# A change to a kernel

A Trainium2 kernel in raw Bass. Each change is traced through the code before it is run; then its result is given, and at the end why.

## The inputs

From the reference program:

~~~python
kernel_name = 'mk_flamingo_gated_d2_seqx_r8_9a874c'
~~~

The reference program's inputs, by name, type and shape:

~~~text
x: float32 [16, 64, 256]
ctx_512: float32 [16, 64, 64]
g_xattn: float32 [2]
g_ffn: float32 [2]
L0_ffn_wq_gate: int32 [704, 256]
L0_ffn_s_gate: float32 [704]
L0_ffn_wq_up: int32 [704, 256]
L0_ffn_s_up: float32 [704]
L0_ffn_wq_down: int32 [256, 704]
L0_ffn_s_down: float32 [256]
L1_xattn_Wc: float32 [256, 256]
L1_xattn_bc: float32 [256]
L1_ffn_gate_w: float32 [32, 256]
L1_ffn_w_gate_proj: float32 [32, 96, 256]
L1_ffn_w_up_proj: float32 [32, 96, 256]
L1_ffn_w_down_proj: float32 [32, 256, 96]
~~~

## The kernel

This version passes the check below. Parts that the changes do not touch are left out, as marked.

~~~python
from contextlib import ExitStack
import concourse.bass as bass
from concourse import mybir
ALU = mybir.AluOpType
ACT = mybir.ActivationFunctionType
AX = mybir.AxisListType
F32 = mybir.dt.float32
F32R = mybir.dt.float32r
I32 = mybir.dt.int32
P = 128
DM = 256
KC = DM // P
TT = 8
TOK = TT * P
HT = TT // 2
BATCH = 16
SEQ = 64
KEYS = 64
G = 4
BLK = 512
EXPERTS = 32
INNER = 96
TOPK = 8
EPQ = 4
CPQ = EPQ * INNER // P
QUADS = EXPERTS // EPQ
WPACK = 3 * DM
# ... lines 28 to 31 left out
MC = EXPERTS * INNER // P
NEG = -3.0e38
VW = 72
VPAD = 80
RING = 3
SLOTS = 6
WRAW = 3
QP = 4
QT = TT // QP
QTOK = TOK // QP
PASS = tuple((q * F0, (q + 1) * F0) for q in range(QP)) + tuple((QP * F0 + h * MC, QP * F0 + (h + 1) * MC)
                                                              for h in range(2))
MOE0 = QP * F0
STEPS = MOE0 + 2 * MC
LOADS = F0 + 2 * MC
GB, UB, MASK = 0, 1, 7
# ... lines 48 to 54 stand in the diff
BESIDE = {0: (((0, 15),), ((0, 16),)), 1: (((0, 17),), ()), 2: (((0, 18),), ((0, 19),)), 3: (((0, 20),), ()),
          4: (((0, 21),), ()), 5: (((0, 22),), ()),
          6: (((0, 23),), ((0, 24),)), 7: (((0, 25),), ()), 8: (((0, 26),), ((0, 27),)), 9: (((0, 28),), ()),
          10: (((0, 29),), ()), 11: (((0, 30),), ()),
          12: (((0, 31),), ((0, 32),)), 13: (((0, 33),), ((0, 34),)), 14: (((1, 0),), ((0, 35),)),
          15: (((1, 1),), ((1, 2), (0, 36))), 16: (((1, 3),), ((1, 4), (0, 37))),
          17: (((1, 5),), ((1, 6), (0, 38))), 18: (((1, 7),), ((1, 8),)), 19: (((1, 9),), ((1, 10),)),
          20: (((1, 11),), ()), 21: (((1, 12),), ()), 22: (((1, 13),), ((1, 14),))}
BESIDE.update({s: ((), ((2, s - 28),)) for s in range(28, 45)})
START = {14: 0, 27: 1}
ROUTED = (22, 44)
BACK_AT = {7: 0, 13: 1, 19: 2, 25: 3}
# ... lines 67 to 74 left out
def pass_of(s):
    return next(p for p, (a, b) in enumerate(PASS) if a <= s < b)
def first(s):
    return s == PASS[pass_of(s)][0]
def last(s):
    return s + 1 == PASS[pass_of(s)][1]
def tokens(p):
    return slice(p * QTOK, (p + 1) * QTOK) if p < QP else slice((p - QP) * BLK, (p - QP + 1) * BLK)
def tiles(p):
    return range(p * QT, (p + 1) * QT) if p < QP else range((p - QP) * HT, (p - QP + 1) * HT)
def backs(p):
    return p * QT if p < QP else TT + (p - QP) * HT
def width(s):
    return QTOK if s < MOE0 else BLK
def quad(s):
    return (s - PASS[pass_of(s)][0]) // CPQ
class Chain:
    def __init__(self, eng, sem):
        self.eng, self.sem, self.n = eng, sem, 0
# ... lines 94 to 97 left out
    def wait(self, value=None):
# ... lines 99 to 102 left out
class Attention:
    def __init__(self, layer, kv_heads, vbd, sb, sem):
        self.layer, self.hk = layer, kv_heads
        self.d = DM // G // kv_heads
# ... lines 107 to 134 left out
        self.x_done = sem(n + "x_done")
# ... lines 136 to 149 left out
    def values_of(self, pair, b):
        at = (pair * BATCH + b) * VW
        return self.vbd[:, at:at + VW]
# ... lines 153 to 173 left out
    def x_bank(self, t):
        if self.layer == 0:
            return DB[0][0] if t < X_TWO else MB
# ... lines 177 to 181 left out
class Feed:
    def __init__(self, sem):
        n = "f_"
        self.w_loaded = [sem(n + f"w_loaded{i}") for i in range(WRAW)]
        self.wf_ready = sem(n + "wf_ready")
        self.wh_ready = sem(n + "wh_ready")
        self.w_split = sem(n + "w_split")
        self.g_done = sem(n + "g_done")
        self.u_done = sem(n + "u_done")
        self.s_ready = sem(n + "s_ready")
        self.sg_done = sem(n + "sg_done")
        self.m_done = sem(n + "m_done")
        self.h_full = sem(n + "h_full")
# ... lines 195 to 203 stand in the diff
        self.gw_split = sem("r_gw_split")
        self.logits_done = sem("r_logits_done")
        self.d_ready = sem("r_d_ready")
        self.e_ready = sem("r_e_ready")
        self.w_ready = sem("r_w_ready")
        self.wt_done = sem("r_wt_done")
        self.wt_hi = sem("r_wt_hi")
        self.wt_lo = sem("r_wt_lo")
        self.wt_zero = sem("r_wt_zero")
        self.sel_loaded = sem("r_sel_loaded")
        self.sel_ready = sem("r_sel_ready")
        self.spread_done = sem("r_spread_done")
        self.chain = sem("r_chain")
def build(nc, x_in, ctx_t, ctx_in, g_xattn, g_ffn, w0, s_gate, s_up, s_down, wc_t, bc, gate_t, w1, ident_in,
          kmask0, kmask1, sel_in, out):
    with ExitStack() as stack:
        def sb(name, shape, dt=F32):
            return stack.enter_context(nc.sbuf_tensor(name, shape, dt))
        def sem(name):
            return stack.enter_context(nc.semaphore(name))
# ... lines 224 to 226 left out
        A = [Attention(0, 8, vbd0, sb, sem), Attention(1, 4, vbd1, sb, sem)]
        F = Feed(sem)
        R = Route(sem)
        x = sb("x", [P, TT, DM])
        ident = sb("ident", [P, P])
        ctx_k = sb("ctx_k", [P, BATCH, KEYS])
        kh = sb("kh", [P, BATCH, KEYS], F32R)
        kl = sb("kl", [P, BATCH, KEYS])
        ctx_v = sb("ctx_v", [P, BATCH, 64])
        tg = sb("tg", [P, 4])
        sg = sb("sg", [P, F0])
# ... lines 238 to 245 stand in the diff
        gwh = sb("gwh", [P, KC, EXPERTS], F32R)
        gwl = sb("gwl", [P, KC, EXPERTS], F32R)
        neghalf = sb("neghalf", [P, TT])
        one = sb("one", [P, 1])
        stats = sb("stats", [P, TT, 6])
        mv = sb("mv", [P, TT, 2])
        ve = sb("ve", [P, TT])
        rstd = sb("rstd", [P, TT])
        nmr = sb("nmr", [P, TT])
        xn = sb("xn", [P, DM])
# ... lines 256 to 260 left out
        xm = sb("xm", [P, DM])
        xb = sb("xb", [P, 2, DM])
# ... lines 263 to 269 left out
        yt = sb("yt", [P, 2, DM])
        yts = sb("yts", [P, KC, P])
        xh = sb("xh", [P, KC, TOK], F32R)
        xl = sb("xl", [P, KC, TOK], F32R)
# ... lines 274 to 276 left out
        wh = sb("wh", [P, SLOTS, WPACK], F32R)
        wl = sb("wl", [P, SLOTS, WPACK], F32R)
# ... lines 279 to 281 left out
        hh = sb("hh", [P, 2, BLK], F32R)
        hl = sb("hl", [P, 2, BLK], F32R)
        ot = sb("ot", [P, KC, BLK])
# ... lines 285 to 289 left out
        sel_raw = ot[:].rearrange("p k n -> p (k n)")
        sel = sb("sel", [P, QUADS * P], F32R)
        wts = sb("wts", [P, 2, BLK], F32R)
        bank = [stack.enter_context(nc.psum_tensor(f"bank{i}", [P, 512], F32)) for i in range(8)]
# ... lines 294 to 297 left out
        i_loaded = sem("i_loaded")
        g_loaded = sem("g_loaded")
        w_const = sem("w_const")
        neg_ready = sem("neg_ready")
        tanh_ready = sem("tanh_ready")
        kh_ready = sem("kh_ready")
        kl_ready = sem("kl_ready")
        v_zeroed = [sem("v_zeroed0"), sem("v_zeroed1")]
        k0_ready = sem("k0_ready")
# ... lines 307 to 313 stand in the diff
            b = slice(2 * t, 2 * t + 2)
            shape = [P, 2, a.hk, KEYS]
            part = kh[:].bitcast(F32) if r == 0 else kl[:]
            slot = (a.layer * TT + t) % RING
            return ops.tensor_tensor(kbd[:, slot, r, :, 0:a.ns].rearrange("p b (h t) -> p b h t", t=KEYS),
                                     part[:, b, :].unsqueeze(2).to_broadcast(shape),
                                     a.kmask[:].unsqueeze(1).unsqueeze(3).to_broadcast(shape), ALU.mult
                                     ).then_inc(ready, 1)
        def value_ones(eng, ops, a):
            for e in range(2):
                ops.memset(a.diagonal(slice(64 * e, 64 * e + 64), 64 + e, 2, 1), 1.0).then_inc(a.ones_ready, 1)
                eng.wait_ge(a.ones_ready, e + 1)
        @block.sync
        def _(sp):
# ... lines 328 to 334 left out
            sp.dma_start(ident[:], ident_in).then_inc(i_loaded, 16)
# ... lines 336 to 338 left out
            for dst, src in ((tg[:, 0:2], g_xattn), (tg[:, 2:4], g_ffn)):
                sp.dma_start(dst, src.rearrange("(a n) -> a n", a=1).to_broadcast([P, 2])).then_inc(g_loaded, 16)
            for half in range(2):
                sp.dma_start(ctx_v[64 * half:64 * half + 64], ctx_in.rearrange("b t d -> t b d")
                             ).then_inc(v_loaded, 16)
            def load(i):
                if i >= WRAW:
                    sp.wait_ge(F.wf_ready if i - WRAW < F0 else F.w_split, i - WRAW + 1)
                dst, src = (wrawi, w0[i:i + 1]) if i < F0 else (wraw, w1[(i - F0) % MC:(i - F0) % MC + 1])
# ... lines 348 to 354 stand in the diff
                sp.dma_start(dst, src).then_inc(w_const, 16)
            sp.dma_start(sel_raw, sel_in).then_inc(R.sel_loaded, 16)
            def store(t0, t1):
                for t in range(t0, t1):
                    sp.wait_ge(F.x_done, TT + t + 1)
                    sp.dma_start(out_v[:, t, :], x[:, t, :]).then_inc(stored, 16)
            for i in range(2, LOADS):
                if i == LOADS - MC + 12:
                    store(0, HT)
# ... lines 364 to 367 left out
        def _(pool):
            ops = nc.gpsimd
            def power(a, t0, t1):
                pool.wait_ge(a.var_ready, t1)
                ops.tensor_scalar(ve[:, t0:t1].unsqueeze(2), mv[:, t0:t1, 1:2], EPS, None, ALU.add
                                  ).then_inc(a.eps_ready, t1 - t0)
                pool.wait_ge(a.eps_ready, t1)
                ops.tensor_tensor(rstd[:, t0:t1], ve[:, t0:t1], neghalf[:, 0:t1 - t0], ALU.pow
                                  ).then_inc(a.pow_ready, t1 - t0)
                pool.wait_ge(a.pow_ready, t1)
                for t in range(t0, t1):
                    ops.tensor_scalar(nmr[:, t:t + 1], mv[:, t, 0:1], rstd[:, t:t + 1], -1.0, ALU.mult, ALU.mult
                                      ).then_inc(a.rstd_ready, 1)
            def power2(a, t):
# ... lines 382 to 386 left out
                ops.tensor_scalar(ve2[:], mv2[:, 1:2], EPS, None, ALU.add).then_inc(a.eps2_ready, 1)
# ... lines 388 to 390 left out
                ops.tensor_scalar(nmr2[:], mv2[:, 0:1], rstd2[:], -1.0, ALU.mult, ALU.mult
                                  ).then_inc(a.rstd2_ready, 1)
            def q_split(a, t):
                src = xn[:].rearrange("p (g d) -> p g d", g=G)
# ... lines 395 to 399 left out
                ops.tensor_tensor(qs[:, :, 0, :], src, one[:].unsqueeze(2).to_broadcast([P, G, 64]), ALU.mult
                                  ).then_inc(a.qh_ready, 1)
                pool.wait_ge(a.qh_ready, t + 1)
                ops.tensor_tensor(qs[:, :, 1, :], src, qs[:, :, 0, :].bitcast(F32), ALU.subtract
# ... lines 404 to 413 left out
            def w_low(i):
                src = wf[:, i % 2, :] if i < F0 else wraw[:, i % WRAW, :]
                pool.wait_ge(F.wh_ready, i + 1)
                slot = (i if i < F0 else i - F0) % SLOTS
                ops.tensor_tensor(wl[:, slot, :], src, wh[:, slot, :].bitcast(F32), ALU.subtract
                                  ).then_inc(F.w_split, 1)
            def tick0(n):
# ... lines 421 to 433 left out
                if u == 2 and 0 <= t - 1 < TT:
                    pool.wait_ge(a.y_done, 2 * t)
                    ops.tensor_tensor(x[:, t - 1, :], x[:, t - 1, :], yt[:, (t - 1) % 2, :], ALU.add).then_inc(a.x_done, 1)
# ... lines 437 to 443 left out
                if n == 12:
                    pool.wait_ge(scales_ready, 1)
                    ops.tensor_tensor(suh[:], sgh[:], su[:], ALU.mult).then_inc(suh_ready, 1)
                if n >= 4 and (n - 4) % 3 == 0 and (n - 4) // 3 < F0:
                    w_low((n - 4) // 3)
            def tick1(h, i):
                a, (t, u), t0 = A[1], divmod(i, 2), h * HT
                for b in due("residual", h, i):
                    power2(a, b)
                if u == 0 and 0 <= t - 2 < HT:
                    b = t0 + t - 2
                    if b >= 2:
                        pool.wait_ge(a.x_done, b - 1)
                    ops.tensor_tensor(xb[:, b % 2, :], x[:, b, :], bcb[:], ALU.add).then_inc(a.xb_ready, 1)
                if u == 1 and t + 2 < HT:
                    q_split(a, t0 + t + 2)
                if u == 1 and t < HT and t0 + t + 2 < TT:
                    for r in range(2):
# ... lines 462 to 467 stand in the diff
            ops.memset(neghalf[:], -0.5).then_inc(neg_ready, 1)
            pool.wait_ge(kh_ready, 1)
            ops.tensor_tensor(kl[:, 0:4], ctx_k[:, 0:4], kh[:, 0:4].bitcast(F32), ALU.subtract).then_inc(kl_ready, 1)
            pool.wait_ge(neg_ready, 2)
            power(A[0], 0, 2)
            q_split(A[0], 0)
            q_split(A[0], 1)
            pool.wait_ge(kl_ready, 1)
            pool.wait_ge(m_loaded, 16)
            for r in range(2):
                key_part(A[0], 1, r)
            pool.wait_ge(v_zeroed[0], 2)
            value_ones(pool, ops, A[0])
            pool.wait_ge(kh_ready, 2)
            ops.tensor_tensor(kl[:, 4:8], ctx_k[:, 4:8], kh[:, 4:8].bitcast(F32), ALU.subtract).then_inc(kl_ready, 1)
            pool.wait_ge(kl_ready, 2)
            for n in range(ALONE + 1):
                tick0(n)
            for s in range(STEPS):
                if s in START:
# ... lines 488 to 493 stand in the diff
                    w_low(F0 + m)
                for k, n in beside(s, 1):
                    tick(k, n + 1)
                if s == 4:
                    ops.memset(wts[:].bitcast(F32), 0.0).then_inc(R.wt_zero, 1)
                if s == 6:
                    ops.memset(vbd1[:], 0.0).then_inc(v_zeroed[1], 1)
                    pool.wait_ge(v_zeroed[1], 1)
                    value_ones(pool, ops, A[1])
# ... lines 503 to 512 left out
        def _(act):
            def copy(dst, src, scale=1.0):
                return nc.scalar.activation(dst, src, ACT.Copy, scale=scale)
            def values(a):
                act.wait_ge(v_zeroed[a.layer], 2 - a.layer)
                for e in range(2):
                    half = slice(64 * e, 64 * e + 64)
                    copy(a.diagonal(half, e * a.d, 2 * a.d, a.d),
                         ctx_v[half].rearrange("p b (j r) -> p j b r", r=2 * a.d)[:, :, :, e * a.d:(e + 1) * a.d],
                         tg[half, 0:1] if a.layer == 0 else 1.0).then_inc(a.v_ready, 1)
            def q_copy(a, t):
# ... lines 524 to 528 left out
                copy(qt[:, t % 2], bank[a.m_bank(t)][:].rearrange("p (g b s) -> p b g s", b=2, s=SEQ)
# ... lines 530 to 538 left out
                                     bias=nmr[:, t:t + 1], scale=rstd[:, t:t + 1]).then_inc(a.xn_ready, 1)
            def next_apply(a, t):
                act.wait_ge(a.rstd2_ready, t + 1)
                if t:
                    act.wait_ge(a.xt_done, t)
                elif a.layer == 1:
                    act.wait_ge(A[0].xt_done, TT)
                nc.scalar.activation(xm[:], x[:, t, :], ACT.Identity, bias=nmr2[:], scale=rstd2[:]
                                     ).then_inc(a.xm_ready, 1)
            def scales():
# ... lines 549 to 555 stand in the diff
                if n >= 2:
                    act.wait_ge(a.pt_done, n - 1)
                elif a.layer == 1:
                    act.wait_ge(A[0].pt_done, A[0].total)
                nc.scalar.activation(pt[:, n % 2, :], dt_[:, n % 2, :], ACT.Exp, scale=a.scale).then_inc(a.p_ready, 1)
            def pt_copy(a, n):
                act.wait_ge(a.pt_done, n + 1)
                if n >= 2:
                    act.wait_ge(a.av_done, n - 1)
                elif a.layer == 1:
                    act.wait_ge(A[0].av_done, A[0].total)
                for j in (0, 2):
                    copy(pts[:, n % 2, j:j + 2, :], bank[a.p_bank(n)][:, j * P:(j + 2) * P].rearrange(
                        "p (j c) -> p j c", c=P)).then_inc(a.pts_ready, 1)
            def yt_copy(t):
# ... lines 571 to 574 left out
                copy(yts[:], bank[a.m_bank(t)][:, 0:DM].rearrange("p (k c) -> p k c", c=P)).then_inc(a.yts_ready, 1)
            def x_high(a, t):
                act.wait_ge(a.xt_done, t + 1)
                if a.layer == 1:
                    act.wait_ge(F.u_done, PASS[t // QT][1])
                copy(xh[:, :, t * P:(t + 1) * P], bank[a.x_bank(t)][:, 0:DM].rearrange("p (k c) -> p k c", c=P)
# ... lines 581 to 587 left out
            def w_high(i):
                if i < F0:
                    act.wait_ge(F.wf_ready, i + 1)
                    src, slot = wf[:, i % 2, :], i
                else:
                    act.wait_ge(F.w_loaded[i % WRAW], 16 * (i // WRAW + 1))
                    act.wait_ge(F.dn_done, i + 1)
                    src, slot = wraw[:, i % WRAW, :], (i - F0) % SLOTS
                copy(wh[:, slot, :], src).then_inc(F.wh_ready, 1)
            def tick0(n):
# ... lines 598 to 616 left out
                if n == 12:
                    act.wait_ge(R.sel_loaded, 16)
                    copy(sel[:], sel_raw).then_inc(R.sel_ready, 1)
                if n == 27:
                    values(A[1])
            def tick1(h, i):
                a, (t, u), t0, n = A[1], divmod(i, 2), h * HT, h * HT * 2 + i
                if u == 1 and t + 1 < HT:
                    q_copy(a, t0 + t + 1)
# ... lines 626 to 635 left out
                if u == 0 and t + 2 < HT:
                    layer_norm(a, t0 + t + 2)
            def tick(k, n):
                tick0(n) if k == 0 else tick1(k - 1, n)
            def gate(s):
                c, w = s % F0, width(s)
                act.wait_ge(F.g_done, s + 1)
                if s >= 2:
                    act.wait_ge(F.sg_done, s - 1)
                nc.scalar.activation(s_t[:, s % 2, 0:w], bank[GB][:, 0:w], ACT.Tanh,
                                     scale=sgh[:, c:c + 1] if s < MOE0 else 0.5).then_inc(F.s_ready, 1)
            def round_h(s):
                w = width(s)
                if s < MOE0:
                    act.wait_ge(F.m_done, s + 1)
                else:
                    act.wait_ge(F.h_full, s - MOE0 + 1)
# ... lines 653 to 670 stand in the diff
            def route_high(h):
                act.wait_ge(R.wt_done, h + 1)
                act.wait_ge(R.wt_zero, 1)
                copy(wts[0:EXPERTS, h, :], bank[PB][0:EXPERTS, :]).then_inc(R.wt_hi, 1)
            act.wait_ge(k_loaded[0], 32)
            copy(kh[:, 0:4], ctx_k[:, 0:4]).then_inc(kh_ready, 1)
            layer_norm(A[0], 0)
            layer_norm(A[0], 1)
            q_copy(A[0], 0)
            act.wait_ge(g_loaded, 32)
            nc.scalar.activation(tg[:], tg[:], ACT.Tanh).then_inc(tanh_ready, 1)
# ... lines 682 to 686 left out
            copy(kh[:, 4:BATCH], ctx_k[:, 4:BATCH]).then_inc(kh_ready, 1)
            for n in range(1, ALONE + 1):
                tick0(n)
            act.wait_ge(scales_ready, 1)
            for s in range(STEPS):
                gate(s)
                if s - 1 in ROUTED:
                    route_exp(ROUTED.index(s - 1))
                if s in START:
                    tick1(START[s], 0)
                for k, n in beside(s, 0):
                    tick(k, n + 1)
                m = s - MOE0 + PREP
# ... lines 700 to 707 stand in the diff
                    route_high(ROUTED.index(s - 1))
                if s + 2 in START:
                    layer_norm(A[1], START[s + 2] * HT)
# ... lines 711 to 717 stand in the diff
            chains = [Chain(dve, a.chain) for a in A]
            routing = Chain(dve, R.chain)
            def ln_stats(a, t0, t1):
                c = chains[a.layer]
                for t in range(t0, t1):
                    done = c.mark(ops.bn_stats(stats[:, t, :], x[:, t, :]))
                c.wait(done)
                for t in range(t0, t1):
                    ops.bn_aggr(mv[:, t, :], stats[:, t, :]).then_inc(a.var_ready, 1)
            def maximum(a, n):
                dve.wait_ge(a.scored, n + 1)
                s = bank[a.s_bank(n)][:].rearrange("p (h t) -> p h t", t=KEYS)
                return chains[a.layer].mark(ops.reduce_max(mx[:, n % 2, :], s, AX.X))
            def shift(a, n, done):
# ... lines 732 to 736 left out
                ops.tensor_tensor(dt_[:, n % 2, :].rearrange("p (h t) -> p h t", t=KEYS),
                                  bank[a.s_bank(n)][:].rearrange("p (h t) -> p h t", t=KEYS),
                                  mx[:, n % 2, :].unsqueeze(2).to_broadcast([P, 8, KEYS]), ALU.subtract
                                  ).then_inc(a.sub_done, 1)
            def normalise(a, t, b2):
                c, q = chains[a.layer], 2 * t + b2
                dve.wait_ge(a.av_done, a.units // 2 * (q + 1))
                o = bank[a.v_bank(q)][:, 0:2 * P].rearrange("p (i c) -> p i c", c=P)
                rs = rc[:, b2, 0:2 * a.hk].rearrange("p (i h) -> p i h", i=2)
                c.link(ops.reciprocal(rs, o[:, :, 64:64 + a.hk]))
                if b2 == 0 and t >= 2:
                    dve.wait_ge(a.x_done if a.layer == 0 else a.yt_done, t - 1)
                elif b2 == 0 and a.layer == 1:
                    dve.wait_ge(A[0].x_done, TT - 1 + t)
                for g2 in range(2):
                    pi, po = slice(64 * g2, 64 * g2 + 64), slice(64 * b2, 64 * b2 + 64)
                    done = ops.tensor_tensor(
                        yt[po, t % 2].rearrange("p (h i g d) -> p i h g d", h=a.hk, i=2, g=2)[:, :, :, g2, :],
                        o[pi, :, 0:64].rearrange("p i (h d) -> p i h d", d=a.d),
                        rs[pi].unsqueeze(3).to_broadcast([64, 2, a.hk, a.d]), ALU.mult)
                done.then_inc(a.y_done, 1)
            def residual(t):
# ... lines 759 to 761 left out
                ops.scalar_tensor_tensor(x[:, t, :], bank[a.m_bank(t)][:, 0:DM], tg[:, 1:2], xb[:, t % 2, :],
                                         ALU.mult, ALU.add).then_inc(a.x_done, 1)
            def next_stats(a, t):
                c = chains[a.layer]
                dve.wait_ge(a.x_done, t + 1)
# ... lines 767 to 772 left out
            def x_low(a, t):
                dve.wait_ge(a.xh_ready, t + 1)
                tok = slice(t * P, (t + 1) * P)
                ops.tensor_tensor(xl[:, :, tok], bank[a.x_bank(t)][:, 0:DM].rearrange("p (k c) -> p k c", c=P),
                                  xh[:, :, tok].bitcast(F32), ALU.subtract).then_inc(a.xl_ready, 1)
            def tick0(n):
# ... lines 779 to 797 left out
                if n == 26:
                    ops.tensor_copy(gwh[:], gw[:]).then_inc(R.gw_split, 1)
                    dve.wait_ge(R.gw_split, 1)
                    ops.tensor_tensor(gwl[:], gw[:], gwh[:].bitcast(F32), ALU.subtract).then_inc(R.gw_split, 1)
            def tick1(h, i):
                a, (t, u), t0, n = A[1], divmod(i, 2), h * HT, h * HT * 2 + i
# ... lines 804 to 817 left out
            def gate(s):
                k, w = s % 2, width(s)
                dve.wait_ge(F.s_ready, s + 1)
                ops.scalar_tensor_tensor(t_t[:, k, 0:w], s_t[:, k, 0:w], 1.0, bank[GB][:, 0:w], ALU.add, ALU.mult
                                         ).then_inc(F.sg_done, 1)
            def multiply(s):
                k, w = s % 2, width(s)
                dve.wait_ge(F.u_done, s + 1)
                dve.wait_ge(F.sg_done, s + 1)
                if s < MOE0:
                    c = s % F0
                    dve.wait_ge(suh_ready, 1)
                    ops.scalar_tensor_tensor(h_t[:, k, 0:w], bank[UB][:, 0:w], suh[:, c:c + 1], t_t[:, k, 0:w],
                                             ALU.mult, ALU.mult).then_inc(F.m_done, 1)
                else:
                    ops.tensor_tensor(t_t[:, k, :], bank[UB][:], t_t[:, k, :], ALU.mult).then_inc(F.m_done, 1)
            def weigh(s):
                k = s % 2
                dve.wait_ge(F.m_done, s + 1)
                dve.wait_ge(R.spread_done, (pass_of(s) - QP) * QUADS + quad(s) + 1)
                ops.tensor_tensor(h_t[:, k, :], bank[MASK][:], t_t[:, k, :], ALU.mult).then_inc(F.h_full, 1)
            def split_h(s):
                k, w = s % 2, width(s)
# ... lines 841 to 859 stand in the diff
                    dve.wait_ge(R.wt_done, h)
                routing.link(ops.tensor_copy(lg[:], bank[A[1].m_bank(h * HT)][:, 3 * P:4 * P].rearrange(
                    "p (t e) -> p t e", e=EXPERTS)))
                for t in range(HT):
                    done = routing.mark(ops.max(top[:, t, :], lg[:, t, :]))
                routing.wait(done)
                ops.tensor_tensor(ew[:], lg[:], top[:, :, 0:1].to_broadcast([P, HT, EXPERTS]), ALU.subtract
                                  ).then_inc(R.d_ready, 1)
                for t in range(HT):
# ... lines 869 to 871 left out
            def route_norm(h):
                dve.wait_ge(R.e_ready, h + 1)
                routing.link(ops.tensor_tensor(ew[:], ew[:], rep[:], ALU.mult))
                routing.link(ops.reduce_sum(esum[:], ew[:], AX.X))
                routing.link(ops.reciprocal(esum[:], esum[:]))
                ops.scalar_tensor_tensor(ew[:], ew[:], 0.5, esum[:].unsqueeze(2).to_broadcast([P, HT, EXPERTS]),
                                         ALU.mult, ALU.mult).then_inc(R.w_ready, 1)
            def route_low(h):
                dve.wait_ge(R.wt_hi, h + 1)
                ops.tensor_tensor(wts[EXPERTS:2 * EXPERTS, h, :], bank[PB][0:EXPERTS, :],
                                  wts[0:EXPERTS, h, :].bitcast(F32), ALU.subtract).then_inc(R.wt_lo, 1)
            ops.memset(vbd0[:, 0:4 * BATCH * VW // 2], 0.0).then_inc(v_zeroed[0], 1)
            dve.wait_ge(x_loaded[0], 16)
            ln_stats(A[0], 0, 2)
            dve.wait_ge(m_loaded, 16)
            dve.wait_ge(kh_ready, 1)
            keys(ops, A[0], 0, 0, k0_ready)
            dve.wait_ge(kl_ready, 1)
            keys(ops, A[0], 0, 1, k0_ready)
            for n in range(ALONE + 1):
                tick0(n)
# ... lines 893 to 906 stand in the diff
                    weigh(s)
                if s - 1 in ROUTED:
# ... lines 909 to 927 stand in the diff
                pe.wait_ge(a.q_split, t + 1)
                if t:
                    pe.wait_ge(a.q_ready, t)
                if a.layer == 0 and t - 3 >= X_TWO:
                    pe.wait_ge(a.xl_ready, t - 2)
                if a.layer == 1 and t == 0:
                    pe.wait_ge(A[0].sub_done, A[0].total)
                if a.layer == 1 and t > HT:
                    pe.wait_ge(a.pts_ready, 2 * (2 * t - 2))
                for g in range(G):
                    done = nc.tensor.transpose(bank[a.m_bank(t)][:, g * P:(g + 1) * P],
                                               qs[:, g, :, :].rearrange("p r d -> p (r d)").bitcast(F32), ident[:])
                done.then_inc(a.q_transposed, 1)
            def scores(a, n):
# ... lines 942 to 954 left out
                for i, gp in enumerate(gps):
                    for r in range(2):
                        done = nc.tensor.matmul(bank[a.s_bank(n)][:, i * a.ns:(i + 1) * a.ns],
# ... lines 958 to 960 left out
            def p_transposes(a, n):
# ... lines 962 to 966 left out
                if a.layer == 1 and n >= 2 * HT:
# ... lines 968 to 970 left out
                    if u == 0 and t - 3 >= HT:
                        pe.wait_ge(a.x_done, t - 2)
                    if u == 1 and t - 2 >= HT:
                        pe.wait_ge(a.yts_ready, t - 1)
                for j in range(4):
                    done = nc.tensor.transpose(bank[a.p_bank(n)][:, j * P:(j + 1) * P],
                                               pt[:, n % 2, j * P:(j + 1) * P], ident[:])
                done.then_inc(a.pt_done, 1)
            def values(a, n):
# ... lines 980 to 989 left out
                for j in range(4):
# ... lines 991 to 993 left out
                    done = nc.tensor.matmul(bank[a.v_bank(q)][:, gp * P:gp * P + VW], pts[:, n % 2, j, :],
                                            a.values_of(pair, q), start=(pair == 0), stop=(pair == a.npair - 1))
                done.then_inc(a.av_done, 1)
            def y_transposes(t):
                a = A[1]
                pe.wait_ge(a.y_done, 2 * (t + 1))
                if t % HT:
                    pe.wait_ge(a.x_done, t)
# ... lines 1002 to 1004 left out
                for k in range(KC):
                    done = nc.tensor.transpose(bank[a.m_bank(t)][:, k * P:(k + 1) * P], yt[:, t % 2, k * P:(k + 1) * P],
                                               ident[:])
                done.then_inc(a.yt_done, 1)
            def project(t):
# ... lines 1010 to 1013 left out
                for k in range(KC):
                    done = nc.tensor.matmul(bank[a.m_bank(t)][:, 0:DM], yts[:, k, :], wc[:, k, :], start=(k == 0),
                                            stop=(k == KC - 1))
                done.then_inc(a.proj_done, 1)
            def x_transposes(a, t):
# ... lines 1019 to 1027 left out
                for k in range(KC):
                    done = nc.tensor.transpose(bank[a.x_bank(t)][:, k * P:(k + 1) * P], xm[:, k * P:(k + 1) * P],
                                               ident[:])
                done.then_inc(a.xt_done, 1)
            def logits(t):
# ... lines 1033 to 1036 left out
                pe.wait_ge(a.x_done, min(t + 2, end))
                if t >= HT:
                    pe.wait_ge(a.pts_ready, 2 * a.total)
                if t == 0:
                    pe.wait_ge(R.gw_split, 2)
                col = 3 * P + t % HT * EXPERTS
                tok = slice(t * P, (t + 1) * P)
                for k in range(KC):
                    for i, (xs, ws) in enumerate(((xh, gwh), (xh, gwl), (xl, gwh))):
                        done = nc.tensor.matmul(bank[a.m_bank(t)][:, col:col + EXPERTS], xs[:, k, tok], ws[:, k, :],
                                                start=(k == 0 and i == 0), stop=(k == KC - 1 and i == 2))
                if t % HT == HT - 1:
                    done.then_inc(R.logits_done, 1)
# ... lines 1050 to 1061 left out
            def tick1(h, i):
                a, (t, u), t0, n = A[1], divmod(i, 2), h * HT, h * HT * 2 + i
                if u == 0 and t + 1 < HT:
                    q_transposes(a, t0 + t + 1)
# ... lines 1066 to 1085 left out
            def product(o, w_sl, slot, rh, rl, first, stop, reopened=False):
                nc.tensor.matmul(o, wh[:, slot, w_sl], rh, start=first, stop=False, skip_group_check=reopened)
                nc.tensor.matmul(o, wh[:, slot, w_sl], rl, start=False, stop=False, skip_group_check=reopened)
                return nc.tensor.matmul(o, wl[:, slot, w_sl], rh, start=False, stop=stop, skip_group_check=reopened)
            def slot_of(s):
                return (s % F0 if s < MOE0 else s - MOE0) % SLOTS
            def gate(s):
                p = pass_of(s)
                if s < F0:
                    pe.wait_ge(F.w_split, s + 1)
                elif s >= MOE0:
                    pe.wait_ge(F.w_split, s - MOE0 + F0 + 1)
                if first(s):
                    pe.wait_ge(A[p // QP].xl_ready, (p + 1) * QT if p < QP else (p - QP + 1) * HT)
# ... lines 1100 to 1104 left out
                for h in range(KC):
                    done = product(bank[GB][:, 0:width(s)], slice(h * P, (h + 1) * P), slot_of(s), xh[:, h, tok],
                                   xl[:, h, tok], h == 0, h == KC - 1)
                done.then_inc(F.g_done, 1)
            def up(s):
                if s == 0:
                    pe.wait_ge(A[0].y_done, TWO // 2)
                else:
                    pe.wait_ge(F.m_done, s)
                tok = tokens(pass_of(s))
                for h in range(KC):
# ... lines 1116 to 1155 stand in the diff
                    done = nc.tensor.transpose(bank[PB][0:EXPERTS, t * P:(t + 1) * P], ew[:, t, :], ident[:])
                done.then_inc(R.wt_done, 1)
            def spread(s):
                h = pass_of(s) - QP
                if quad(s) == 0:
                    pe.wait_ge(R.sel_ready, 1)
                    pe.wait_ge(R.wt_lo, h + 1)
                if s > MOE0:
                    pe.wait_ge(F.h_full, s - MOE0)
                nc.tensor.matmul(bank[MASK][:], sel[:, quad(s) * P:(quad(s) + 1) * P], wts[:, h, :], start=True,
                                 stop=True).then_inc(R.spread_done, 1)
            pe.wait_ge(i_loaded, 16)
            q_transposes(A[0], 0)
            scores(A[0], 0)
            for n in range(ALONE):
                tick0(n)
            for s in range(STEPS):
# ... lines 1173 to 1182 stand in the diff
                if s:
                    down(s - 1)
                for k, n in beside(s, 1):
                    tick(k, n)
                if s + 1 in START:
                    q_transposes(A[1], START[s + 1] * HT)
# ... lines 1189 to 1196 stand in the diff
    import numpy as np
    import concourse.bacc as bacc
    from concourse import mybir as mb
    from concourse.bass_utils import run_bass_kernel_spmd as run
    A = np.asarray
    def halves(rows, n):
        return rows.reshape(n, P, KC, P).transpose(0, 3, 2, 1).reshape(n, P, DM)
    def own_rows(heads):
        return np.tile(np.repeat(np.eye(heads, dtype=np.float32), 64 // heads, axis=0), (2, 1))
    pad = F0 * P - HIDDEN
    gate0 = np.pad(A(L0_ffn_wq_gate), ((0, pad), (0, 0)))
    up0 = np.pad(A(L0_ffn_wq_up), ((0, pad), (0, 0)))
    down0 = np.pad(A(L0_ffn_wq_down).T, ((0, pad), (0, 0)))
    w0 = np.concatenate([halves(gate0, F0), halves(up0, F0), down0.reshape(F0, P, DM)], 2)
    s_gate = np.pad(A(L0_ffn_s_gate), (0, pad)).reshape(F0, P).T
    s_up = np.pad(A(L0_ffn_s_up), (0, pad)).reshape(F0, P).T
    def rows(w):
        return w.reshape(EXPERTS // EPQ, EPQ, CPQ, 32, DM).transpose(0, 2, 1, 3, 4).reshape(MC * P, DM)
    w1 = np.concatenate([halves(rows(A(L1_ffn_w_gate_proj)), MC), halves(rows(A(L1_ffn_w_up_proj)), MC),
                         rows(A(L1_ffn_w_down_proj).transpose(0, 2, 1)).reshape(MC, P, DM)], 2)
    ctx = A(ctx_512)
    ins = {
        "x_in": A(x).reshape(TOK, DM),
        "ctx_t": ctx.transpose(2, 0, 1).reshape(64, BATCH * KEYS),
        "ctx_in": ctx,
        "g_xattn": A(g_xattn),
        "g_ffn": A(g_ffn),
# ... lines 1224 to 1230 stand in the diff
        "w1": w1,
        "ident_in": np.eye(P, dtype=np.float32),
        "kmask0": own_rows(8),
        "kmask1": own_rows(4),
        "sel_in": np.pad(np.tile(np.repeat(np.eye(EXPERTS, dtype=np.float32), 32, axis=1), (2, 1)),
                         ((0, P - 2 * EXPERTS), (0, 0))),
    }
    nc = bacc.Bacc("TRN2", target_bir_lowering=False, num_devices=1)
    arrays, args = {}, []
# ... lines 1240 to 1243 left out
    args.append(nc.dram_tensor("out", (TOK, DM), F32, kind="ExternalOutput").ap())
    build(nc, *args)
    r = run(nc, [arrays], core_ids=[0])
    return r.results[0]["out"].reshape(BATCH, SEQ, DM)
~~~

## The check

Each version is built for the chip and then run in the instruction-level simulator with its race detector on. The run must end, and the outputs must be finite and agree with the reference within bounds. A version can fail by a data race, a semaphore race, a deadlock, NaN or inf, wrong values, a read of memory that it has not written, or a refusal by the build. The simulator fills memory that was never written with NaN and refuses most reads of bytes that still belong to an earlier tile.

## Change 1, to the kernel above

~~~diff
--- before.py
+++ after.py
@@ -48,7 +48,6 @@
 DB = ((2, 2),) * QP + ((2, 3), (4, 5))
 SB, PB, VB, MB = 4, 5, 6, 7
 SB2 = 3
-BACK = ((2, 3, 2, 3), (2, 3, 6, 0))
 TWO = 12
 X_TWO = 2
 ALONE = 15
@@ -195,9 +194,8 @@
         self.hh_ready = sem(n + "hh_ready")
         self.h_split = sem(n + "h_split")
         self.dn_done = sem(n + "dn_done")
-        self.ot_act = sem(n + "ot_act")
-        self.ot_dve = sem(n + "ot_dve")
-        self.back_done = sem(n + "back_done")
+        self.pair_done = sem(n + "pair_done")
+        self.taken = sem(n + "taken")
         self.x_done = sem(n + "x_done")
 class Route:
     def __init__(self, sem):
@@ -238,8 +236,7 @@
         su = sb("su", [P, F0])
         sgh = sb("sgh", [P, F0])
         suh = sb("suh", [P, F0])
-        sd = sb("sd", [P, KC])
-        sdt = sb("sdt", [P, KC])
+        sdb = sb("sdb", [P, DM])
         wc = sb("wc", [P, KC, DM])
         bcb = sb("bcb", [P, DM])
         gw = sb("gw", [P, KC, EXPERTS])
@@ -307,7 +304,7 @@
         bcb_ready = sem("bcb_ready")
         scales_ready = sem("scales_ready")
         suh_ready = sem("suh_ready")
-        sdt_ready = sem("sdt_ready")
+        sdb_ready = sem("sdb_ready")
         stored = sem("stored")
         block = stack.enter_context(nc.Block())
         def keys(ops, a, t, r, ready):
@@ -348,7 +345,7 @@
                 sp.dma_start(dst[:, i % WRAW, :], src.rearrange("a p n -> (a p) n")).then_inc(F.w_loaded[i % WRAW], 16)
             for i in range(2):
                 load(i)
-            for dst, src in ((sg[:], s_gate), (su[:], s_up), (sd[:], s_down),
+            for dst, src in ((sg[:], s_gate), (su[:], s_up), (sdb[:], s_down.rearrange("(a n) -> a n", a=1).to_broadcast([P, DM])),
                              (wc[:], wc_t.rearrange("(k p) n -> p k n", p=P)),
                              (bcb[:], bc.rearrange("(a n) -> a n", a=1).to_broadcast([P, DM])),
                              (gw[:], gate_t.rearrange("(k p) n -> p k n", p=P)), (A[1].kmask[:], kmask1)):
@@ -462,6 +459,11 @@
                         key_part(a, t0 + t + 2, r)
             def tick(k, n):
                 tick0(n) if k == 0 else tick1(k - 1, n)
+            def add_quarter(p):
+                t0, t1 = p * QT, (p + 1) * QT
+                pool.wait_ge(F.taken, p + 1)
+                ops.tensor_tensor(x[:, t0:t1, :], x[:, t0:t1, :], ot[:, 0, :].rearrange("p (t d) -> p t d", d=DM), ALU.add
+                                  ).then_inc(F.x_done, QT)
             half = 4 * BATCH * VW // 2
             ops.memset(vbd0[:, half:], 0.0).then_inc(v_zeroed[0], 1)
             ops.memset(one[:], 1.0).then_inc(neg_ready, 1)
@@ -488,6 +490,8 @@
                     tick1(START[s], 0)
                 for k, n in beside(s, 0):
                     tick(k, n + 1)
+                if s in BACK_AT:
+                    add_quarter(BACK_AT[s])
                 m = s - MOE0 + PREP - 1
                 if 0 <= m < 2 * MC:
                     pool.wait_ge(F.h_split, s)
@@ -549,7 +553,7 @@
                 act.wait_ge(w_const, 16 * 7)
                 act.wait_ge(tanh_ready, 1)
                 copy(sgh[:], sg[:], 0.5).then_inc(scales_ready, 1)
-                copy(sdt[:], sd[:], tg[:, 2:3]).then_inc(sdt_ready, 1)
+                copy(sdb[:], sdb[:], tg[:, 2:3]).then_inc(sdb_ready, 1)
                 copy(bcb[:], bcb[:], tg[:, 1:2]).then_inc(bcb_ready, 1)
             def exp(a, n):
                 act.wait_ge(a.sub_done, n + 1)
@@ -653,18 +657,6 @@
                 if s >= 2:
                     act.wait_ge(F.dn_done, s - 1)
                 copy(hh[:, s % 2, 0:w], h_t[:, s % 2, 0:w]).then_inc(F.hh_ready, 1)
-            def take_out(p):
-                act.wait_ge(F.dn_done, PASS[p][1])
-                if p:
-                    act.wait_ge(F.back_done, backs(p))
-                if p < QP:
-                    act.wait_ge(R.sel_ready, 1)
-                    act.wait_ge(sdt_ready, 1)
-                    for h in range(KC):
-                        copy(ot[:, h, 0:QTOK], bank[DB[p][h]][:, h * QTOK:(h + 1) * QTOK], sdt[:, h:h + 1]
-                             ).then_inc(F.ot_act, 1)
-                else:
-                    copy(ot[:, 0, :], bank[DB[p][0]][:], tg[:, 3:4]).then_inc(F.ot_act, 1)
             def route_exp(h):
                 act.wait_ge(R.d_ready, h + 1)
                 nc.scalar.activation(ew[:], ew[:], ACT.Exp).then_inc(R.e_ready, 1)
@@ -700,8 +692,6 @@
                 if 0 <= m < 2 * MC:
                     w_high(F0 + m)
                 round_h(s)
-                if s and first(s):
-                    take_out(pass_of(s) - 1)
                 for k, n in beside(s, 1):
                     tick(k, n + 1)
                 if s - 1 in ROUTED:
@@ -711,7 +701,6 @@
                 if s + 1 in START:
                     layer_norm(A[1], START[s + 1] * HT + 1)
                     q_copy(A[1], START[s + 1] * HT)
-            take_out(2 + QP - 1)
         @block.vector
         def _(dve):
             ops = nc.vector
@@ -841,19 +830,23 @@
                 dve.wait_ge(F.hh_ready, s + 1)
                 ops.tensor_tensor(hl[:, k, 0:w], h_t[:, k, 0:w], hh[:, k, 0:w].bitcast(F32), ALU.subtract
                                   ).then_inc(F.h_split, 1)
-            def take_out(p):
+            def take_quarter(p):
                 dve.wait_ge(F.dn_done, PASS[p][1])
-                dve.wait_ge(F.back_done, backs(p))
-                ops.tensor_scalar(ot[:, 1, :], bank[DB[p][1]][:], tg[:, 3:4], None, ALU.mult).then_inc(F.ot_dve, 1)
-            def add_quarter(p):
-                t0, t1 = p * QT, (p + 1) * QT
-                dve.wait_ge(F.back_done, t1)
-                ops.tensor_tensor(x[:, t0:t1, :], bank[DB[p][0]][:].rearrange("p (t d) -> p t d", d=DM),
-                                  x[:, t0:t1, :], ALU.add).then_inc(F.x_done, QT)
-            def add_tile(p, t):
-                tile = tiles(p)[t]
-                dve.wait_ge(F.back_done, backs(p) + t + 1)
-                ops.tensor_tensor(x[:, tile, :], bank[BACK[p - QP][t]][:, 0:DM], x[:, tile, :], ALU.add).then_inc(F.x_done, 1)
+                dve.wait_ge(sdb_ready, 1)
+                dve.wait_ge(R.sel_ready, 1)
+                if p:
+                    dve.wait_ge(F.x_done, backs(p))
+                ops.tensor_tensor(ot[:, 0, :].rearrange("p (t d) -> p t d", d=DM),
+                                  bank[DB[p][0]][:].rearrange("p (t d) -> p t d", d=DM),
+                                  sdb[:].unsqueeze(1).to_broadcast([P, QT, DM]), ALU.mult).then_inc(F.taken, 1)
+            def add_pair(p, i):
+                t0 = tiles(p)[2 * i]
+                if p == QP:
+                    dve.wait_ge(F.dn_done, PASS[p][1])
+                else:
+                    dve.wait_ge(F.pair_done, i + 1)
+                ops.scalar_tensor_tensor(x[:, t0:t0 + 2, :], bank[DB[p][i]][:].rearrange("p (t d) -> p t d", d=DM),
+                                         tg[:, 3:4], x[:, t0:t0 + 2, :], ALU.mult, ALU.add).then_inc(F.x_done, 2)
             def route(h):
                 dve.wait_ge(R.logits_done, h + 1)
                 if h:
@@ -893,14 +886,14 @@
             for s in range(STEPS):
                 if s:
                     split_h(s - 1)
+                if s in BACK_AT:
+                    take_quarter(BACK_AT[s])
                 if s - 2 in ROUTED:
                     route_low(ROUTED.index(s - 2))
                 if s in START:
                     tick1(START[s], 0)
                 for k, n in beside(s, 0):
                     tick(k, n + 1)
-                if s in BACK_AT:
-                    add_quarter(BACK_AT[s])
                 gate(s)
                 multiply(s)
                 if s >= MOE0:
@@ -909,19 +902,16 @@
                     route_norm(ROUTED.index(s - 1))
                 for k, n in beside(s, 1):
                     tick(k, n + 1)
-                if s == PASS[QP + 1][0]:
-                    take_out(QP)
-                if 0 <= s - PASS[QP + 1][0] - 1 < HT:
-                    add_tile(QP, s - PASS[QP + 1][0] - 1)
+                if 0 <= s - PASS[QP + 1][0] - 1 < HT // 2:
+                    add_pair(QP, s - PASS[QP + 1][0] - 1)
                 if s in BACK_AT:
                     dve.wait_ge(F.x_done, backs(BACK_AT[s] + 1))
                     ln_stats(A[1], backs(BACK_AT[s]), backs(BACK_AT[s] + 1))
                 if s in ROUTED:
                     route(ROUTED.index(s))
             split_h(STEPS - 1)
-            take_out(QP + 1)
-            for t in range(HT):
-                add_tile(QP + 1, t)
+            for i in range(HT // 2):
+                add_pair(QP + 1, i)
         @block.tensor
         def _(pe):
             def q_transposes(a, t):
@@ -1116,40 +1106,34 @@
                     done = product(bank[UB][:, 0:width(s)], slice(DM + h * P, DM + (h + 1) * P), slot_of(s),
                                    xh[:, h, tok], xl[:, h, tok], h == 0, h == KC - 1)
                 done.then_inc(F.u_done, 1)
+            def down_part(s, t, hs, ws, i):
+                p = pass_of(s)
+                return nc.tensor.matmul(bank[DB[p][t // 2]][:, t % 2 * DM:(t % 2 + 1) * DM],
+                                        hs[:, s % 2, t * P:(t + 1) * P], ws[:, slot_of(s), 2 * DM:3 * DM],
+                                        start=first(s) and i == 0 and t % 2 == 0, stop=last(s) and i == 2,
+                                        skip_group_check=True)
             def down(s):
-                p, k, w = pass_of(s), s % 2, width(s)
-                pe.wait_ge(F.h_split, s + 1)
+                p = pass_of(s)
+                pe.wait_ge(F.hh_ready, s + 1)
                 if first(s) and 0 < p <= QP:
-                    pe.wait_ge(F.x_done, backs(p))
+                    pe.wait_ge(F.taken, p)
                 if first(s) and p == QP:
                     pe.wait_ge(R.d_ready, 1)
                 if first(s) and p == QP + 1:
                     pe.wait_ge(A[1].xl_ready, TT)
                     pe.wait_ge(R.wt_lo, 2)
-                for h in range(KC):
-                    at = h * QTOK if p < QP else 0
-                    done = product(bank[DB[p][h]][:, at:at + w], slice(2 * DM + h * P, 2 * DM + (h + 1) * P),
-                                   slot_of(s), hh[:, k, 0:w], hl[:, k, 0:w], first(s) and (h == 0 or p >= QP), last(s),
-                                   reopened=True)
-                    if h == 0 and s + 1 >= MOE0 and s + 1 < STEPS and quad(s + 1) * CPQ == s + 1 - PASS[pass_of(s + 1)][0]:
-                        spread(s + 1)
-                done.then_inc(F.dn_done, 1)
-            def back_quarter(p):
-                pe.wait_ge(F.ot_act, KC * (p + 1))
-                for t in range(QT):
-                    for h in range(KC):
-                        done = nc.tensor.transpose(bank[DB[p][0]][:, t * DM + h * P:t * DM + (h + 1) * P],
-                                                   ot[:, h, t * P:(t + 1) * P], ident[:])
-                done.then_inc(F.back_done, QT)
-            def back_tile(p, t):
-                pe.wait_ge(F.ot_act, KC * QP + p - QP + 1)
-                pe.wait_ge(F.ot_dve, p - QP + 1)
-                if t >= 2 or p > QP:
-                    pe.wait_ge(F.x_done, backs(p) + t - 1 if p == QP else backs(p))
-                for h in range(KC):
-                    done = nc.tensor.transpose(bank[BACK[p - QP][t]][:, h * P:(h + 1) * P], ot[:, h, t * P:(t + 1) * P],
-                                               ident[:])
-                done.then_inc(F.back_done, 1)
+                for t in range(len(tiles(p))):
+                    down_part(s, t, hh, wh, 0)
+                    down_part(s, t, hh, wl, 1)
+                if s + 1 >= MOE0 and s + 1 < STEPS and quad(s + 1) * CPQ == s + 1 - PASS[pass_of(s + 1)][0]:
+                    spread(s + 1)
+                pe.wait_ge(F.h_split, s + 1)
+                for t in range(len(tiles(p))):
+                    done = down_part(s, t, hl, wh, 2)
+                    if s == STEPS - 1 and t % 2:
+                        done.then_inc(F.pair_done, 1)
+                if s < STEPS - 1:
+                    done.then_inc(F.dn_done, 1)
             def route_transposes(h):
                 pe.wait_ge(R.w_ready, h + 1)
                 for t in range(HT):
@@ -1173,10 +1157,6 @@
                 gate(s)
                 if s in START:
                     scores(A[1], START[s] * 2 * HT)
-                if s in BACK_AT:
-                    back_quarter(BACK_AT[s])
-                if 0 <= s - PASS[QP + 1][0] - 1 < HT:
-                    back_tile(QP, s - PASS[QP + 1][0] - 1)
                 for k, n in beside(s, 0):
                     tick(k, n)
                 up(s)
@@ -1189,8 +1169,6 @@
                 if s - 1 in ROUTED:
                     route_transposes(ROUTED.index(s - 1))
             down(STEPS - 1)
-            for t in range(HT):
-                back_tile(QP + 1, t)
 def kernel(x, ctx_512, g_xattn, g_ffn, L0_ffn_wq_gate, L0_ffn_s_gate, L0_ffn_wq_up, L0_ffn_s_up, L0_ffn_wq_down,
            L0_ffn_s_down, L1_xattn_Wc, L1_xattn_bc, L1_ffn_gate_w, L1_ffn_w_gate_proj, L1_ffn_w_up_proj,
            L1_ffn_w_down_proj):
@@ -1224,7 +1202,7 @@
         "w0": w0,
         "s_gate": s_gate,
         "s_up": s_up,
-        "s_down": A(L0_ffn_s_down).reshape(KC, P).T,
+        "s_down": A(L0_ffn_s_down),
         "wc_t": A(L1_xattn_Wc).T,
         "bc": A(L1_xattn_bc),
         "gate_t": A(L1_ffn_gate_w).T,
~~~

### Trace

1. Hunks in order.
 - `BACK` goes. Semaphores `ot_act`, `ot_dve`, `back_done` go; `pair_done` and `taken` come.
 - `sd`, `sdt` (2 floats each) become `sdb` [P, 256]; `sdt_ready` becomes `sdb_ready`; the `s_down` DMA is broadcast.
 - Pool gains `add_quarter` (reads `ot[:, 0]`, updates `x`, raises `F.x_done`), called at `BACK_AT`.
 - ACT scales `sdb` in place and loses `take_out`.
 - DVE gets `take_quarter` (bank 2 to `ot`) and `add_pair` (banks 2, 3, 4, 5 into `x`); `take_quarter` moves to the start of the step.
 - PE: `down` swaps operands, so tokens land on partitions; it waits `hh_ready`, then `h_split`. The back transposes go.
 - Host: `s_down` is passed flat.

2. Constants. `BACK_AT` keys are 7, 13, 19, 25, and `BACK_AT` and `ROUTED` fit F0 = 6. MC = 32*96/128 = 24, so MOE0 = 24 and STEPS = 72. Passes are 0-5, 6-11, 12-17, 18-23, 24-47, 48-71. QT = 2, HT = 4, `backs` = 0, 2, 4, 6, 8, 12.

3. Is the new `down` the same product? The stationary operand is `hs[:, s % 2, t*P:(t+1)*P]` [128 hidden, 128 tokens], the moving one `ws[:, slot, 512:768]` [128 hidden, 256]. `lhsT.T @ rhs` gives [tokens, 256]. The host packs `down0.reshape(F0, P, DM)` and the w1 rows with hidden on partitions, so the sum is right. The three terms hh*wh, hh*wl, hl*wh are those of `product`. The output is 1 KiB at offset 0 or 1 KiB of one bank, inside 2 KiB. All operands are F32R tiles, as before.

4. Do the two groups in one bank harm each other? Trip s = 0: t = 0, i = 0 has start and clears bank 2's bits; t = 0, i = 1 adds; t = 1, i = 0 has no start, finds columns 256-511 clear and overwrites; i = 1 adds; the hl terms then add. The Trainium skill's PSUM page names this idiom (first_mm only on the first matmul, disjoint columns). At s = 24, t = 2 gives `t % 2 == 0` and starts bank 3 separately; at s = 48 banks 4 and 5 alike. At a middle step such as 30 no start is set. Sound.

5. Bank 2 between passes. `take_quarter(0)` at DVE step 7 waits `dn_done` 6, from down(5) in PE step 6. down(6), in PE step 7, waits `F.taken, 1`. The last trip is take_quarter(3) at step 25, waiting `dn_done` 24; down(24) waits `taken` 4. The read and the next start are ordered. At p = 0, gate(0) waited `xl_ready` 2, which covers the x transposes of tiles 0 and 1 in bank 2. Bank 3 at p = 4 keeps `R.d_ready, 1`; banks 4 and 5 keep `xl_ready, TT` and `wt_lo, 2`. Dropping `x_done` from PE loses nothing for bank 2, since nothing writes it from `ot` any more.

6. Are hh and hl safe with the split wait? hh matmuls follow `hh_ready, s + 1`; hl matmuls follow `h_split, s + 1`. The next writer of the hh slot waits `dn_done, s - 1`, raised by the last hl matmul of step s-2; `split_h` follows that through `hh_ready`. PE matmuls complete in order, so one increment at the end covers both. Closed.

7. Weight slots. `w_high` waits `dn_done, i + 1`, which looks small: for m = 0 it is 7, although slot 0 is last used at s = 18. The effective order is ACT `gate(s)` waiting `g_done, s + 1`, behind which down(s-2) is complete. Pool's `w_low` waits `h_split, s`, which needs `u_done` of s-1 and so down(s-3). Both chains pass through gate and up, and every new matmul of down(s-1) still stands before gate(s+1). PREP is in left-out lines but unchanged.

8. `spread(s + 1)` now sits before the `h_split` wait. It waits `h_full, s + 1 - MOE0`, supplied by weigh(s) in DVE step s. For s + 1 = 24 it waits `wt_lo` 1, from route_low at DVE step 24, after split_h(23); nothing there waits on down(23). For 48, `wt_lo` 2 comes at step 46. DVE's `dn_done` 24 wait is at step 25. No cycle.

9. `ot`. `sel_raw` is a view of `ot`; `take_quarter` waits `R.sel_ready, 1`, raised in ACT tick 12, before step 0 (ALONE = 15). Later writes wait `F.x_done, backs(p)` = 2, 4, 6, from pool's add of the previous quarter. Pool reads after `taken, p + 1`. The view is 2*256 = 512 floats, equal to BLK. Pool touches only SBUF. DVE has one PSUM input.

10. Pool now writes `x`. Are other accesses ordered? ACT's `next_apply` read of tile t leads to xm, transposes, xh, xl, gate, dn_done, taken; DVE's statistics lead to rstd2 before that. DVE `ln_stats(A[1])` waits `x_done, backs(p + 1)` = 2, 4, 6, 8. ACT and pool reads of layer 1 follow var_ready. Deadlock at step 7: pool runs tick0(26), then the add; DVE has run its own tick0(26) before waiting at the step's end. At 13 and 19 the order is the same, at 25 there is no tick. Bodies of several ticks are left out, but pool's add stands before pool's second group of ticks and DVE's wait after its own.

11. Could two engines raising `F.x_done` race? Pool gives 2, 4, 6, 8. DVE waits for 8 at step 25 and raises 10, 12 at steps 49, 50, then 14, 16. Producers are therefore ordered. SP's store waits 9, 10, 11, 12: value 10 means tiles 0 and 1 are both written. Final stores wait 13 to 16 likewise.

12. Last step. down(71) omits `dn_done`; do any waits need 72? Printed waits reach 48 (`add_pair` at QP), s-1 = 70 in `round_h`, and 54 in `w_high`. `pair_done` rises at t = 1 and t = 3. DVE then reads bank 4 while PE writes bank 5: different banks. `tiles(5)[2*i]` = 4, 6, matching columns t % 2.

13. `sdb`. The seven DMAs still make `w_const` 16*7. The 1-D rearrange equals that of `bc`. ACT scales it after `tanh_ready`, and DVE waits `sdb_ready, 1`, which also covers tg[:, 3:4] for `add_pair`. Scale per column d times tanh(g_ffn[0]) matches the old per-partition scale of transposed output. Layer 1 uses tg[:, 3:4] only, as before.

14. Space grows by 1024 - 16 = 1008 bytes per partition. Several tiles are in left-out lines, so the total cannot be formed; this is a residual risk.

15. Weighing. No fault is found in ordering, values or counts. The riskiest new access is pool's in-place add to `x` from `ot`, closed by `pool.wait_ge(F.taken, p + 1)` and, on reuse, `dve.wait_ge(F.x_done, backs(p))`. The shared bank start is closed by `t % 2 == 0`. The forecast is a pass.

Verdict before the run: it passes the check (chance of passing: 88 in 100).

### Result

The version passed the check. It also gave the right result on a Trainium2 chip.

## Why change 1 passed

A near version failed with a data race:

~~~text
PsumBankConflict: PSUM bank conflict (core 0): DVE READ(bank4) and the earlier PE WRITE(bank4) both use PSUM bank 4, partitions 0-31, and nothing orders them: the earlier instruction is PE instruction #2294 and engine DVE is only synchronized with PE instructions through #2293.
Prior Instruction I-6381 :  PE Matmult out=[dt.float32@bank4_set+256:[[512, 128], [1, 256]]] in=[dt.float32r@wh_set+4352:[[4608, 128], [1, 256]], dt.float32r@hl_set+640:[[1024, 128], [1, 128]]] start_tensor_calc=False stop_tensor_calc=True tile_size=(128, 128) tile_position=(0, 0)  update:S[f_tile_done]++1
[cut]
~~~

From that version to this one (the hunks that bear on the fault; 2 others are left out):

~~~diff
--- before.py
+++ after.py
@@ -840,12 +840,12 @@
                                   bank[DB[p][0]][:].rearrange("p (t d) -> p t d", d=DM),
                                   sdb[:].unsqueeze(1).to_broadcast([P, QT, DM]), ALU.mult).then_inc(F.taken, 1)
-            def add_tile(p, t):
-                tile = tiles(p)[t]
+            def add_pair(p, i):
+                t0 = tiles(p)[2 * i]
                 if p == QP:
                     dve.wait_ge(F.dn_done, PASS[p][1])
                 else:
-                    dve.wait_ge(F.tile_done, t + 1)
-                ops.scalar_tensor_tensor(x[:, tile, :], bank[DB[p][t // 2]][:, t % 2 * DM:(t % 2 + 1) * DM], tg[:, 3:4],
-                                         x[:, tile, :], ALU.mult, ALU.add).then_inc(F.x_done, 1)
+                    dve.wait_ge(F.pair_done, i + 1)
+                ops.scalar_tensor_tensor(x[:, t0:t0 + 2, :], bank[DB[p][i]][:].rearrange("p (t d) -> p t d", d=DM),
+                                         tg[:, 3:4], x[:, t0:t0 + 2, :], ALU.mult, ALU.add).then_inc(F.x_done, 2)
             def route(h):
                 dve.wait_ge(R.logits_done, h + 1)
@@ -911,6 +911,6 @@
                     route(ROUTED.index(s))
             split_h(STEPS - 1)
-            for t in range(HT):
-                add_tile(QP + 1, t)
+            for i in range(HT // 2):
+                add_pair(QP + 1, i)
         @block.tensor
         def _(pe):
@@ -1131,6 +1131,6 @@
                 for t in range(len(tiles(p))):
                     done = down_part(s, t, hl, wh, 2)
-                    if s == STEPS - 1:
-                        done.then_inc(F.tile_done, 1)
+                    if s == STEPS - 1 and t % 2:
+                        done.then_inc(F.pair_done, 1)
                 if s < STEPS - 1:
                     done.then_inc(F.dn_done, 1)
~~~

The sharpest risk is the last `down`. Two token tiles share one bank, and DVE drains it while PE is still working through the step. At s = 71, tiles t = 0 and t = 1 both write bank 4, at columns 0-255 and 256-511, and `hl` matmuls follow for all four tiles.

The increment under `if s == STEPS - 1 and t % 2:` comes only from t = 1 and t = 3. `dve.wait_ge(F.pair_done, i + 1)` therefore admits the bank 4 read after that bank's last matmul. The next writes go to bank 5.

The near version raised `tile_done` after every tile and read tile 0 after the first increment. Its message shows DVE synchronised through PE #2293 and reading bank 4, while #2294 writes `bank4_set+256`. The operands identify #2294: `hl_set+640` is 512 + 128, slot 1 and t = 1, and `wh_set+4352` is 5*768 + 512, slot 5. Both match s = 71.

The columns are disjoint, but the bank and quadrants are the same. The message enforces that rule, and the Trainium skill's PSUM page says such an overlap raises `PSUM_COLLISION` on hardware and can return wrong data. No chip run of the near version is shown.

In pass 4, `dve.wait_ge(F.dn_done, PASS[p][1])` waits for the whole of down(47), and later writes go to banks 4 and 5.

The trace in hindsight. Step 12 decided the case: it set `pair_done` at t = 1 and t = 3 and found DVE on bank 4 while PE writes bank 5. Step 15 ranked Pool's add into `x` as the riskiest access, whereas the near version broke at the bank handover of step 12. 

The space total left open in step 14 is settled by the build. The unprinted tick bodies behind step 10 and the unprinted value of `PREP` behind step 7 caused no fault in the run. The chip result was right, but it does not by itself prove each ordering.

To carry over. When a drain of PSUM is split so that it overlaps the last matmuls, check that each completion increment follows the last write to the whole bank that the reader touches, not just to its columns.
